# A change to a kernel

A Trainium2 kernel in raw Bass. Each change is traced through the code before it is run; then its result is given, and at the end why.

## The inputs

The reference program's inputs, by name, type and shape:

~~~text
x: float32 [8, 256, 256]
ctx_768: float32 [8, 120, 192]
L0_xattn_W_proj: float32 [192, 256]
L0_xattn_b_proj: float32 [256]
L0_xattn_g_state: float32 [256]
L0_xattn_beta_state: float32 [256]
L0_xattn_g_input: float32 [256]
L0_xattn_beta_input: float32 [256]
L0_xattn_g_out: float32 [256]
L0_xattn_beta_out: float32 [256]
L0_xattn_W_u: float32 [512, 256]
L0_xattn_b_u: float32 [256]
L0_xattn_W_r: float32 [512, 256]
L0_xattn_b_r: float32 [256]
L0_xattn_W_n: float32 [512, 256]
L0_xattn_b_n: float32 [256]
L1_xattn_ln1_g: float32 [256]
L1_xattn_ln1_b: float32 [256]
L1_xattn_a1_Wq: float32 [256, 1024]
L1_xattn_a1_Wk: float32 [256, 1024]
L1_xattn_a1_Wv: float32 [256, 1024]
L1_xattn_a1_Wo: float32 [1024, 256]
L1_xattn_a1_bo: float32 [256]
L1_xattn_ln2_g: float32 [256]
L1_xattn_ln2_b: float32 [256]
L1_xattn_a2_Wq: float32 [256, 1024]
L1_xattn_a2_Wk: float32 [192, 1024]
L1_xattn_a2_Wv: float32 [192, 1024]
L1_xattn_a2_Wo: float32 [1024, 256]
L1_xattn_a2_bo: float32 [256]
L1_xattn_ln3_g: float32 [256]
L1_xattn_ln3_b: float32 [256]
L1_xattn_ff_Wp: float32 [256, 2048]
L1_xattn_ff_bp: float32 [2048]
L1_xattn_ff_Wo: float32 [1024, 256]
L1_xattn_ff_bo: float32 [256]
~~~

## The kernel

This version passes the check below. Parts that the changes do not touch are left out, as marked.

~~~python
from collections import namedtuple
from contextlib import ExitStack
import concourse.bass as bass
from concourse import mybir
F32 = mybir.dt.float32
F32R = mybir.dt.float32r
ALU = mybir.AluOpType
ACT = mybir.ActivationFunctionType
AX = mybir.AxisListType
B, S, D = 8, 256, 256
SC, DC = 120, 192
HEADS, DH = 16, 64
PAIRS = HEADS // 2
FF = 1024
KT = D // 128
NT = S // 128
EPS = 1e-5
L0B = 2
L0T = L0B * NT
# ... lines 20 to 22 left out
VW = 3 * DH
# ... lines 24 to 33 left out
KTILES = {"L0_xattn_W_proj": 2, "L0_xattn_W_r": 4, "L0_xattn_W_u": 4, "L0_xattn_W_n": 4,
          "L1_xattn_a1_Wq": 2, "L1_xattn_a1_Wk": 2, "L1_xattn_a1_Wv": 2, "L1_xattn_a1_Wo": PAIRS,
          "L1_xattn_a2_Wq": 2, "L1_xattn_a2_Wk": 2, "L1_xattn_a2_Wv": 2, "L1_xattn_a2_Wo": PAIRS,
          "L1_xattn_ff_Wp": 2, "L1_xattn_ff_Wo": FF // 128}
NCOL = {w: D if w.startswith("L0") or w.endswith("Wo") else 2 * FF if w.endswith("Wp") else HEADS * DH for w in KTILES}
# ... lines 39 to 65 left out
Phase = namedtuple("Phase", "n cols gamma beta bias wo")
A1 = Phase(1, S, "L1_xattn_ln1_g", "L1_xattn_ln1_b", "L1_xattn_a1_bo", "L1_xattn_a1_Wo")
A2 = Phase(2, SC, "L1_xattn_ln2_g", "L1_xattn_ln2_b", "L1_xattn_a2_bo", "L1_xattn_a2_Wo")
FFN = Phase(3, 0, "L1_xattn_ln3_g", "L1_xattn_ln3_b", "L1_xattn_ff_bo", "L1_xattn_ff_Wo")
STEPS = 2 * B * PAIRS
def phase_of(b):
    return (A1, A2, FFN)[b // B]
def products_until(b, g):
    if b < B:
        return PAIRS * b + g + 1
    return PAIRS * B + 6 * (b - B) + (2, 2, 3, 3, 5, 5, 6, 6)[g]
def key_product(b, c):
    return PAIRS * B + 6 * (b - B) + (1, 4)[c]
def query_product(b, c):
    return PAIRS * B + 6 * (b - B) + (2, 3, 5, 6)[c]
# ... lines 81 to 86 left out
def build(nc, x, ctx_p, weights, params, rows, ident_in, x1_dram, x2_dram, x3_dram, out):
    es = ExitStack()
    with es:
        def sb(name, shape, dt=F32, where=es):
            return where.enter_context(nc.sbuf_tensor(name, shape, dt))
# ... lines 92 to 98 left out
        ident = sb("ident", [128, 128])
# ... lines 100 to 109 left out
        ones = sb("ones", [128, S])
# ... lines 111 to 157 left out
            keep = sb("l0_keep", [128, KT, L0T * 128], where=l0)
            cand = sb("l0_cand", [128, KT, L0T * 128], where=l0)
            x1o = sb("l0_out", [128, L0T, D], where=l0)
        with ExitStack() as l1:
            xin = sb("x_in", [128, NT, D], where=l1)
            xhat = sb("xhat", [128, NT, D], where=l1)
            hf = xhat
            xb = sb("x_plus_bias", [128, 2, NT, D], where=l1)
            hh = sb("hT_hi", [128, 2, KT, S], F32R, where=l1)
            hl = sb("hT_lo", [128, 2, KT, S], F32R, where=l1)
            xo = sb("x_out", [128, NT, D], where=l1)
            with ExitStack() as att:
                qkh = sb("qkT_hi", [128, PAIRS, 2, S], F32R, where=att)
                qkl = sb("qkT_lo", [128, PAIRS, 2, S], F32R, where=att)
                vh = sb("v_hi", [128, NT, PAIRS * VW], F32R, where=att)
                vl = sb("v_lo", [128, NT, PAIRS * VW], F32R, where=att)
                p = sb("p", [128, 2, 2, NT * S], where=att)
                pTh = sb("pT_hi", [128, 2, 2, NT * S], F32R, where=att)
                pTl = sb("pT_lo", [128, 2, 2, NT * S], F32R, where=att)
# ... lines 177 to 184 stand in the diff
                cin = sb("ctx_in", [SC, D], where=att)
                ch = sb("cT_hi", [128, KT, SC], F32R, where=att)
                cl = sb("cT_lo", [128, SC], F32R, where=att)
            kdh = qkh[:, :, 1, 0:2 * SC]
            kdl = qkl[:, :, 1, 0:2 * SC]
            gl = p[:, 0, 0, :].rearrange("p (a n) -> p a n", a=2)
            fu = p[:, 0, 1, :].rearrange("p (a n) -> p a n", a=2)
            fh = qkh[:, :, 0, :]
            fl = qkl[:, :, 0, :]
        bank = [es.enter_context(nc.psum_tensor(f"bank{i}", [128, 512], F32)) for i in range(8)]
        consts_in = sem("consts_in")
        passed = sem("passed")
        neg_half_ready = sem("neg_half_ready")
        half_b_ready = sem("half_b_ready")
        zeros_ready = sem("zeros_ready")
        staged = [sem(f"weights_staged{i}") for i in range(STAGES)]
        w_hi_ready = sem("w_hi_ready")
        w_ready = sem("w_ready")
        z = {n: sem("l0_" + n) for n in (
            "x_in0", "x_in1", "c_in0", "c_in1", "rows_in", "xT", "cT", "xT_full", "xT_hi", "xT_split", "cT_hi", "cT_split", "stats",
            "rstd", "xhat", "tokT", "tok", "tokT_hi", "tokT_split", "tok_full", "tok_hi", "tok_split", "scores",
            "negmax", "exp", "pT", "pT_hi", "pT_split", "routed", "rstats", "rrstd", "rhat", "psT", "ps_full",
            "ps_hi", "ps_split", "inT", "in_full", "in_hi", "in_split", "gate_r", "tanh_r", "rps", "rps_hi",
            "rps_split", "gate_u", "tanh_u", "kept", "gate_n", "cand", "new_step", "new", "new_tok", "ostats", "orstd",
            "ohat", "scaled", "out", "stored")}
# ... lines 210 to 218 stand in the diff
        def load_weights(sp, first, last):
            for n in range(first, last):
                if n >= STAGES:
                    sp.wait_ge(w_ready, n - STAGES + 1)
                for c, col, width, at, twice in UNITS[n].src:
                    dst, src, done = stage[:, n % STAGES, at:at + width], weights[c][:, col:col + width], staged[n % STAGES]
                    if twice:
                        sp.dma_start(dst[0:RC, :], src[0:RC, :]).then_inc(done, 16)
                        sp.dma_start(dst[RC:2 * RC, :], src[0:RC, :]).then_inc(done, 16)
                    else:
                        sp.dma_start(dst, src).then_inc(done, 16)
        def unit_of(buf, n):
            u = UNITS[n]
            part = buf[:, u.at:u.at + u.width].rearrange("p (a n) -> p a n", a=2)
            return part[:, :, u.half * HALF:(u.half + 1) * HALF]
        def weights_hi(act, n):
            act.wait_ge(staged[n % STAGES], staged_until(n))
            src, dst = stage[:, n % STAGES, :].rearrange("p (a n) -> p a n", a=2), unit_of(WH, n)
            if UNITS[n].scaled:
                nc.scalar.mul(dst, src, DH ** -0.5).then_inc(w_hi_ready, 1)
            else:
                nc.scalar.copy(dst, src).then_inc(w_hi_ready, 1)
        def weights_lo(dve, n):
# ... lines 242 to 244 left out
            if UNITS[n].scaled:
                nc.vector.scalar_tensor_tensor(out=dst, in0=src, scalar=DH ** -0.5, in1=hi,
                                               op0=ALU.mult, op1=ALU.subtract).then_inc(w_ready, 1)
# ... lines 248 to 266 left out
        def k_src(b, c, e):
            return k_bank(b, c)[e * DH:(e + 1) * DH, 0:4 * SC].rearrange("p (g n) -> p g n", g=4)
        def k_dst(buf, c, e):
            return buf[e * DH:(e + 1) * DH, 4 * c:4 * c + 4, e * SC:(e + 1) * SC]
# ... lines 271 to 276 left out
        def score_bank(G, e):
            return bank[(2 * G + e) % 3 if G < STEPS // 2 else G % 3]
        def scores_at(G, e, t):
            if G < STEPS // 2:
                return score_bank(G, e)[:, t * S:(t + 1) * S]
            return score_bank(G, e)[:, t * S + e * SC:t * S + (e + 1) * SC]
        def cols_of(G):
            return S if G < STEPS // 2 else SC
# ... lines 285 to 288 left out
        def _(sp):
            for a in (z, y):
                sp.sem_inc(a["stored"], 16)
            def batches(dram, first, n):
                return dram[bass.ds(first, n), :, :].rearrange("b (t p) d -> p (b t) d", p=128)
            def load_x(it):
                if it >= 2:
                    sp.wait_ge(z["xT"], it - 1)
                    sp.wait_ge(z["xhat"], it - 1)
                sp.dma_start(x0[:, it % 2, :, :], batches(x, it * L0B, L0B)).then_inc(z[f"x_in{it % 2}"], 16)
            def load_c(it):
                if it >= 2:
                    sp.wait_ge(z["cT"], it - 1)
                csrc = ctx_p[bass.ds(it * L0B, L0B), :, :].rearrange("b s d -> s b d")
                sp.dma_start(c0[:, it % 2, :, 0:DC], csrc[:, :, 0:DC]).then_inc(z[f"c_in{it % 2}"], 16)
                sp.dma_start(c0[:, it % 2, :, DC:D], csrc[:, :, 128:DC]).then_inc(z[f"c_in{it % 2}"], 16)
            def store_first(it):
                sp.wait_ge(z["out"], it + 1)
                sp.dma_start(batches(x1_dram, it * L0B, L0B), x1o[:, :, :]).then_inc(z["stored"], 16)
            load_c(0)
            sp.dma_start(ident[:, :], ident_in).then_inc(consts_in, 16)
            load_x(0)
            sp.dma_start(pp[:, :], params).then_inc(consts_in, 16)
            load_weights(sp, 0, 1)
            for i in range(len(ROWS)):
                sp.dma_start(row(ROWS[i]), rows[i:i + 1, :].partition_broadcast(128)).then_inc(z["rows_in"], 16)
            load_weights(sp, 1, STAGES)
            load_x(1)
            load_c(1)
            load_weights(sp, STAGES, 12 - STAGES)
# ... lines 319 to 322 left out
            load_weights(sp, 12 - STAGES, 12)
            for it in range(NI):
                store_first(it)
            sp.wait_ge(z["stored"], 16 * (NI + 1))
            source = (x1_dram, x2_dram, x3_dram)
            result = (x2_dram, x3_dram, out)
            def load(b):
                if b >= 1:
                    sp.wait_ge(y["xb"], b)
                    sp.wait_ge(y["xhat"], b * NT)
                if b >= B:
                    sp.wait_ge(y["stored"], 16 * (b - B + 2))
                sp.dma_start(xin[:, :, :], batches(source[b // B], b % B, 1)).then_inc(y["in"], 16)
            def load_context(b):
                if b > B:
                    sp.wait_ge(y["cT"], b - B)
                csrc = ctx_p[bass.ds(b - B, 1), :, :].rearrange("b s d -> (b s) d")
                sp.dma_start(cin[:, 0:DC], csrc[:, 0:DC]).then_inc(y["c_in"], 16)
                sp.dma_start(cin[:, DC:D], csrc[:, 128:DC]).then_inc(y["c_in"], 16)
# ... lines 342 to 365 stand in the diff
            nc.gpsimd.memset(neg_half[:, :], -0.5).then_inc(neg_half_ready, 1)
            pool.wait_ge(neg_half_ready, 1)
            def scale_and_shift(inv, var, shift, nm, stats, done, it):
                pool.wait_ge(stats, it + 1)
                nc.gpsimd.tensor_tensor(inv[:, :], var[:, :], neg_half[:, :], ALU.pow).then_inc(done, 1)
                pool.wait_ge(done, 2 * it + 1)
                nc.gpsimd.tensor_tensor(shift[:, :], nm[:, :], inv[:, :], ALU.mult).then_inc(done, 1)
            def state_scale(it):
                scale_and_shift(rstdx, vx, nmrx, negmx, z["stats"], z["rstd"], it)
            def full_xT(it):
                pool.wait_ge(z["xT_split"], it + 1)
                if it >= 2:
                    pool.wait_ge(z["kept"], it - 1)
                nc.gpsimd.tensor_tensor(xTf[:, it % 2, :, :], xTh[:, :, :].bitcast(F32), xTl[:, :, :].bitcast(F32),
                                        ALU.add).then_inc(z["xT_full"], 1)
            def gain_out(it):
                pool.wait_ge(z["ohat"], it + 1)
                if it == 0:
                    pool.wait_ge(z["rows_in"], 16 * len(ROWS))
                nc.gpsimd.tensor_tensor(x1o[:, :, :], x1o[:, :, :],
                                        row("L0_xattn_g_out").unsqueeze(1).broadcast_to([128, L0T, D]),
                                        ALU.mult).then_inc(z["scaled"], 1)
                pool.wait_ge(z["scaled"], it + 1)
                nc.gpsimd.tensor_tensor(x1o[:, :, :], x1o[:, :, :],
                                        row("L0_xattn_beta_out").unsqueeze(1).broadcast_to([128, L0T, D]),
# ... lines 391 to 404 left out
                if it >= 1:
                    gain_out(it - 1)
            state_scale(0)
            full_xT(0)
            routed_scale(0)
            for it in range(NI):
                first_layer(it)
            out_scale(NI - 1)
            gain_out(NI - 1)
            nc.gpsimd.memset(ones[:, :], 1.0).then_inc(neg_half_ready, 1)
            pool.wait_ge(neg_half_ready, 2)
            def inverse_std(b):
                pool.wait_ge(y["stats"], (b + 1) * 3 * NT)
                nc.gpsimd.tensor_tensor(rstd[:, 0:NT], mv[:, 0:NT, 1], neg_half[:, 0:NT], ALU.pow
                                        ).then_inc(y["rstd"], 1)
            def add_bias(b):
                pool.wait_ge(y["in"], (b + 1) * 16)
                if b >= 2:
                    pool.wait_ge(y["out"], b - 1)
# ... lines 424 to 435 stand in the diff
                pool.wait_ge(y["o_hi"], G + 1)
                nc.gpsimd.tensor_tensor(ol[:, G % PAIRS, :], of[:, :], oh[:, G % PAIRS, :].bitcast(F32),
# ... lines 438 to 444 stand in the diff
                    add_bias(b + 1)
                if G >= 1:
                    split_o(G - 1)
            inverse_std(0)
            add_bias(0)
            for G in range(STEPS):
                step(G)
            for b in range(2 * B, 3 * B):
                if b == 2 * B:
                    split_o(STEPS - 1)
                if b + 1 < 3 * B:
                    inverse_std(b + 1)
                    add_bias(b + 1)
        @block.scalar
        def _(act):
            act.wait_ge(consts_in, 16 * 2)
            iu = KT * PCOLS.index("L0_xattn_b_u")
            nc.scalar.mul(half_b[:, :], pp[:, iu:iu + 2 * KT], 0.5).then_inc(half_b_ready, 1)
            act.wait_ge(half_b_ready, 1)
            def hi_xT(it):
# ... lines 465 to 467 left out
                for kt in range(KT):
                    nc.scalar.copy(xTh[:, kt, :], bank[(5, 0)[kt]][:, :]).then_inc(z["xT_hi"], 1)
            def hi_context(it):
                act.wait_ge(z["cT"], it + 1)
                nc.scalar.copy(cTh[:, :, :], first_c()).then_inc(z["cT_hi"], 1)
# ... lines 473 to 478 left out
            def hi_tokens(it):
                act.wait_ge(z["tok_full"], it + 1)
                nc.scalar.copy(tkh[:, :, :], tkf[:, :, :]).then_inc(z["tok_hi"], 1)
# ... lines 482 to 487 left out
            def hi_pT(it):
                act.wait_ge(z["pT"], it + 1)
                nc.scalar.copy(pTh0[:, :], bank[2][0:SC, :]).then_inc(z["pT_hi"], 1)
            def state_gains(it):
# ... lines 492 to 496 left out
                for kt in range(KT):
                    act.wait_ge(z["ps_full"], KT * it + kt + 1)
                    nc.scalar.copy(psh[:, kt, :], psf[:, kt, :]).then_inc(z["ps_hi"], 1)
            def routed_gains(it):
# ... lines 501 to 505 left out
                for kt in range(KT):
                    act.wait_ge(z["in_full"], KT * it + kt + 1)
                    nc.scalar.copy(inh[:, kt, :], inf[:, kt, :]).then_inc(z["in_hi"], 1)
# ... lines 509 to 583 left out
            normalise_out(NI - 1)
            def prepare(b):
                act.wait_ge(y["h_full"], (b + 1) * KT)
                nc.scalar.copy(hh[:, b % 2, :, :], hf[:, :, :]).then_inc(y["h_hi"], 1)
            def round_context(b):
                act.wait_ge(y["cT"], b - B + 1)
                nc.scalar.copy(ch[:, :, :], c_src()).then_inc(y["cT_hi"], 1)
            def softmax_pair(G):
                cols = cols_of(G)
                for e in range(2):
                    act.wait_ge(y["negmax"], 2 * G + e + 1)
                    for t in range(NT):
                        last = nc.scalar.activation(p[:, G % 2, e, t * cols:(t + 1) * cols],
                                                    scores_at(G, e, t), ACT.Exp,
                                                    bias=negmax[:, G % 2, t, e:e + 1],
                                                    accum_out=expsum[:, G % 2, t, e:e + 1])
                    last.then_inc(y["exp"], 1)
            def round_pT(G):
                r, n = (128, NT * S) if cols_of(G) == S else (SC, S)
# ... lines 603 to 611 stand in the diff
            def round_keys(b, c):
                act.wait_ge(y["qk"], key_product(b, c))
                for e in range(2):
                    last = nc.scalar.copy(k_dst(kdh, c, e), k_src(b, c, e))
                last.then_inc(y["qk_hi"], 1)
            def round_queries(b, c):
                act.wait_ge(y["qk"], query_product(b, c))
                nc.scalar.copy(qkh[:, 2 * c:2 * c + 2, 0, :], q_src(b, c)).then_inc(y["qk_hi"], 1)
            def round_values(b, c):
                act.wait_ge(y["v"], value_product(b, c))
                nc.scalar.copy(v_dst(vh, b, c), v_src(b, c)).then_inc(y["v_hi"], 1)
            def step_self(G):
                b, i = divmod(G, PAIRS)
                turn = b == B - 1
                if i == 4:
                    round_values(b, 1)
                if i == 5:
                    round_values(b, 3)
                if i == 6:
                    if turn:
                        round_queries(B, 0)
                    else:
                        round_values(b + 1, 0)
                if i == 7:
                    round_values(b + 1, 0 if turn else 2)
                round_pT(G)
                softmax_pair(G + 1)
                if i == 3:
                    prepare(b + 1)
                if i <= 4:
                    round_self(b, i + 3)
                elif not turn:
                    round_self(b + 1, i - 5)
                elif i == 5:
                    round_keys(B, 0)
                elif i == 6:
                    round_queries(B, 1)
                if b == 0 and i in (0, 2, 4):
                    weights_hi(act, 9 + i // 2)
                if turn and i <= 2:
# ... lines 652 to 659 stand in the diff
                if i == 4 and more:
                    round_context(b + 1)
                if i == 5 and more:
                    round_keys(b + 1, 0)
                if i == 6 and more:
                    round_values(b + 1, 0)
                round_pT(G)
                if G + 1 < STEPS:
                    softmax_pair(G + 1)
                if i == 3:
                    prepare(b + 1)
                if i == 0:
                    round_keys(b, 1)
                if i in (1, 2):
                    round_queries(b, i + 1)
                if i == 3:
                    round_values(b, 1)
                if i in (5, 6) and more:
                    round_queries(b + 1, i - 5)
                if b == B and i in (3, 4):
                    act.wait_ge(y["wo"], B)
# ... lines 681 to 687 stand in the diff
                    act.wait_ge(y["up"], it * 8 + j + 1)
                    if 8 * it + j >= 2:
                        act.wait_ge(y["glu"], it * 8 + j - 1)
                    nc.scalar.activation(gl[:, j % 2, :], bank[j % 4][:, S:2 * S], ACT.Gelu,
                                         bias=pp[:, NPC - 8 + j:NPC - 7 + j]).then_inc(y["gelu"], 1)
# ... lines 693 to 699 stand in the diff
                    prepare(b + 1)
            def round_f(it, j):
                act.wait_ge(y["glu"], it * 8 + j + 1)
                if it >= 1:
                    act.wait_ge(y["down"], 8 * (it - 1) + j + 1)
                nc.scalar.copy(fh[:, j, :], fu[:, j % 2, :]).then_inc(y["f_hi"], 1)
            act.wait_ge(z["out"], NI)
            weights_hi(act, 8)
            round_context(B)
            prepare(0)
            round_self(0, 0)
            round_values(0, 0)
            round_self(0, 1)
            softmax_pair(0)
            round_values(0, 2)
            round_self(0, 2)
            for G in range(STEPS // 2):
                step_self(G)
            for G in range(STEPS // 2, STEPS):
# ... lines 719 to 722 left out
        def _(dve):
# ... lines 724 to 734 left out
            def normalise(dst, src, stat, inv, n, done):
                for t in range(n):
                    nc.vector.tensor_scalar(dst(t), src(t), stat[:, t, 0:1], inv[:, t:t + 1],
                                            ALU.subtract, ALU.mult).then_inc(done, 1)
# ... lines 739 to 751 left out
            def state_stats(it):
# ... lines 753 to 756 left out
                nc.vector.tensor_scalar(negmx[:, :], mvx[:, :, 0], -1.0, None, ALU.mult)
# ... lines 758 to 776 left out
            def full_tokens(it):
# ... lines 778 to 780 left out
                nc.vector.tensor_tensor(tkf[:, :, :], bank[4][0:SC, :].rearrange("p (b n) -> p b n", b=L0B),
                                        row("L0_xattn_b_proj")[0:SC].unsqueeze(1).broadcast_to([SC, L0B, D]),
# ... lines 783 to 787 left out
            def max_first(it):
# ... lines 789 to 792 left out
                nc.vector.tensor_scalar(nms0[:, :], nm0[:, :], D ** -0.5, None, ALU.mult).then_inc(z["negmax"], 1)
            def lo_pT(it):
                dve.wait_ge(z["pT_hi"], it + 1)
# ... lines 796 to 809 left out
            def routed_stats(it):
                nonlocal steps
                dve.wait_ge(z["exp"], it + 1)
                nc.vector.scalar_tensor_tensor(out=e2[:, :], in0=sum0[:, :], scalar=EPS, in1=sum0[:, :],
                                               op0=ALU.mult, op1=ALU.mult)
# ... lines 815 to 818 left out
                nc.vector.tensor_scalar(negm2[:, :], mv2[:, :, 0], -1.0, None, ALU.mult)
                nc.vector.tensor_tensor(ve2[:, :], mv2[:, :, 1], e2[:, :], ALU.add).then_inc(z["rstats"], 1)
            def out_stats(it):
# ... lines 822 to 825 left out
                nc.vector.tensor_scalar(negm[:, :], mv[:, :, 0], -1.0, None, ALU.mult)
                nc.vector.tensor_scalar(ve[:, :], mv[:, :, 1], 4.0 * EPS, None, ALU.add).then_inc(z["ostats"], 1)
            def first_layer(it):
# ... lines 829 to 838 left out
                for m in range(KT):
                    dve.wait_ge(z["tanh_r"], it * KT + m + 1)
                    nc.vector.scalar_tensor_tensor(out=tr[:, m, :], in0=tr[:, m, :], scalar=1.0, in1=psf[:, m, :],
                                                   op0=ALU.add, op1=ALU.mult).then_inc(z["rps"], 1)
                if front:
                    lo_tokens(it + 1)
                for m in range(KT):
                    dve.wait_ge(z["rps_hi"], it * KT + m + 1)
                    nc.vector.scalar_tensor_tensor(out=rpl[:, m, :], in0=tr[:, m, :], scalar=0.5,
                                                   in1=rph[:, m, :].bitcast(F32), op0=ALU.mult,
# ... lines 849 to 854 left out
                for m in range(KT):
                    dve.wait_ge(z["tanh_u"], it * KT + m + 1)
                    last = nc.vector.scalar_tensor_tensor(out=keep[:, m, :], in0=tu[:, m, :], scalar=-1.0,
                                                          in1=xTf[:, it % 2, m, :], op0=ALU.add, op1=ALU.mult)
# ... lines 859 to 868 left out
                for m in range(KT):
                    dve.wait_ge(z["cand"], it * KT + m + 1)
                    nc.vector.scalar_tensor_tensor(out=cand[:, m, :], in0=tu[:, m, :], scalar=1.0, in1=cand[:, m, :],
                                                   op0=ALU.add, op1=ALU.mult).then_inc(z["new_step"], 1)
# ... lines 873 to 894 left out
            def prepare_stats(b):
                dve.wait_ge(y["in"], 16 * (b + 1))
                statistics(lambda t: xin[:, t, :], mv, NT, y["stats"], b * 3 * NT)
            def prepare_xhat(b):
                dve.wait_ge(y["rstd"], b + 1)
                normalise(lambda t: xhat[:, t, :], lambda t: xin[:, t, :], mv, rstd, NT, y["xhat"])
            def prepare_full(b, bk):
                dve.wait_ge(y["hT"], b + 1)
                for kt in range(KT):
                    nc.vector.tensor_scalar(hf[:, kt, :], bank[bk][:, kt * S:(kt + 1) * S],
                                            pcol(phase_of(b).gamma, kt), pcol(phase_of(b).beta, kt), ALU.mult, ALU.add
# ... lines 906 to 908 left out
                nc.vector.tensor_tensor(hl[:, b % 2, :, :], hf[:, :, :], hh[:, b % 2, :, :].bitcast(F32),
                                        ALU.subtract).then_inc(y["h_split"], 1)
            def context_low(b):
                dve.wait_ge(y["cT_hi"], b - B + 1)
                nc.vector.tensor_tensor(cl[:, :], c_src()[:, 0, :], ch[:, 0, :].bitcast(F32), ALU.subtract)
                nc.vector.tensor_tensor(ch[RC:2 * RC, 1, :], c_src()[RC:2 * RC, 1, :],
                                        ch[RC:2 * RC, 1, :].bitcast(F32), ALU.subtract).then_inc(y["cT_lo"], 1)
            def row_max(G):
                dve.wait_ge(y["scores"], G + 1)
                if cols_of(G) == S:
                    for e in range(2):
                        nc.vector.tensor_reduce(negmax[:, G % 2, :, e],
                                                score_bank(G, e)[:, :].rearrange("p (t n) -> p t n", t=NT),
                                                AX.X, ALU.max, negate=True).then_inc(y["negmax"], 1)
                else:
                    nc.vector.tensor_reduce(
                        negmax[:, G % 2, :, :],
                        score_bank(G, 0)[:, :].rearrange("p (t n) -> p t n", t=NT)[:, :, 0:2 * SC]
                        .rearrange("p t (e n) -> p t e n", e=2), AX.X, ALU.max, negate=True
# ... lines 928 to 934 stand in the diff
                for e in range(2):
                    dve.wait_ge(y["pT_hi"], 2 * G + e + 1)
                    nc.vector.tensor_tensor(pTl[0:r, G % 2, e, 0:n], bank[4 + e][0:r, 0:n],
# ... lines 938 to 947 stand in the diff
                if b < 2 * B:
                    dve.wait_ge(y["wo"], b + 1)
                else:
                    dve.wait_ge(y["down"], 8 * (b - 2 * B + 1))
                for t in range(NT):
                    acc = bank[7][:, t * D:(t + 1) * D] if b < 2 * B else bank[7 - t][:, 0:D]
                    last = nc.vector.tensor_tensor(xo[:, t, :], acc, xb[:, b % 2, t, :], ALU.add)
                last.then_inc(y["out"], 1)
            def self_low(b, g):
                dve.wait_ge(y["qk_hi"], products_until(b, g))
                nc.vector.tensor_tensor(qkl[:, g, :, :], qk_src(), qkh[:, g, :, :].bitcast(F32),
                                        ALU.subtract).then_inc(y["qk_lo"], 1)
            def keys_low(b, c):
                dve.wait_ge(y["qk_hi"], key_product(b, c))
                for e in range(2):
                    last = nc.vector.tensor_tensor(k_dst(kdl, c, e), k_src(b, c, e), k_dst(kdh, c, e).bitcast(F32),
                                                   ALU.subtract)
                last.then_inc(y["qk_lo"], 1)
            def queries_low(b, c):
# ... lines 967 to 974 left out
            def step_self(G):
                b, i = divmod(G, PAIRS)
# ... lines 977 to 1019 left out
            def step_cross(G):
                b, i = divmod(G, PAIRS)
                more = b + 1 < 2 * B
                inverse_sums(G)
                if G + 1 < STEPS:
# ... lines 1025 to 1057 left out
            def zero_keys(c, read):
                dve.wait_ge(y["scores"], read)
                for k_ in (kdh, kdl):
                    nc.vector.memset(k_[0:DH, 4 * c:4 * c + 4, SC:2 * SC].bitcast(F32), 0.0)
                    last = nc.vector.memset(k_[DH:128, 4 * c:4 * c + 4, 0:SC].bitcast(F32), 0.0)
# ... lines 1063 to 1067 left out
            def feed_forward(b):
                it = b - 2 * B
                for j in range(FF // 128):
                    dve.wait_ge(y["gelu"], it * 8 + j + 1)
                    if 8 * it + j >= 2:
                        dve.wait_ge(y["f_lo"], it * 8 + j - 1)
                    nc.vector.scalar_tensor_tensor(out=fu[:, j % 2, :], in0=bank[j % 4][:, 0:S],
                                                   scalar=pp[:, NPC - 16 + j:NPC - 15 + j], in1=gl[:, j % 2, :],
                                                   op0=ALU.add, op1=ALU.mult).then_inc(y["glu"], 1)
                    if j >= 1:
                        f_low(it, j - 1)
                    if it == 0 and j == 1:
                        normalise_o(STEPS - 1)
# ... lines 1081 to 1096 left out
            for v_ in (vh, vl):
                for pr in range(PAIRS):
                    last = nc.vector.memset(v_[:, :, pr * VW + DH:pr * VW + 2 * DH].bitcast(F32), 0.0)
# ... lines 1100 to 1111 left out
            for G in range(STEPS // 2):
                step_self(G)
            for G in range(STEPS // 2, STEPS):
# ... lines 1115 to 1118 left out
        def _(pe):
# ... lines 1120 to 1133 left out
            def first_xT(it):
# ... lines 1135 to 1137 left out
                for t in range(L0T):
                    for kt in range(KT):
                        last = nc.tensor.transpose(bank[(5, 0)[kt]][:, t * 128:(t + 1) * 128],
                                                   x0[:, it % 2, t, kt * 128:(kt + 1) * 128], ident[:, :])
                last.then_inc(z["xT"], 1)
            def first_cT(it):
# ... lines 1144 to 1146 left out
                for c in range(L0B):
                    for kt in range(KT):
                        last = nc.tensor.transpose(bank[4][:, kt * 256 + c * SC:kt * 256 + (c + 1) * SC],
                                                   c0[:, it % 2, c, kt * 128:(kt + 1) * 128], ident[0:SC, 0:SC])
# ... lines 1151 to 1166 left out
            def first_scores(it):
# ... lines 1168 to 1171 left out
                for t in range(L0T):
                    tt, cc = slice(t * 128, (t + 1) * 128), slice(t // NT * SC, (t // NT + 1) * SC)
# ... lines 1174 to 1177 left out
            def first_pT(it):
                pe.wait_ge(z["exp"], it + 1)
                for t in range(L0T):
                    last = nc.tensor.transpose(bank[2][0:SC, t * 128:(t + 1) * 128], p0[:, t, :], ident[:, :])
                last.then_inc(z["pT"], 1)
            def first_routed(it):
# ... lines 1184 to 1189 left out
                for t in range(L0T):
                    tt = slice(t * 128, (t + 1) * 128)
                    last = product(bank[(1, 3)[t // 2]][:, t % 2 * D:(t % 2 + 1) * D],
                                   [((pTh0[:, tt], pTl0[:, tt]), (tkh[:, t // NT, :], tkl[:, t // NT, :]))])
                last.then_inc(z["routed"], 1)
            def state_T(it):
# ... lines 1196 to 1199 left out
                for t in range(L0T):
                    for kt in range(KT):
                        last = nc.tensor.transpose(bank[(5, 0)[kt]][:, t * 128:(t + 1) * 128],
                                                   xh0[:, t, kt * 128:(kt + 1) * 128], ident[:, :])
                last.then_inc(z["psT"], 1)
            def routed_T(it):
                pe.wait_ge(z["rhat"], it + 1)
                for t in range(L0T):
                    for kt in range(KT):
                        last = nc.tensor.transpose(bank[(1, 3)[kt]][:, t * 128:(t + 1) * 128],
                                                   rt[:, t, kt * 128:(kt + 1) * 128], ident[:, :])
                last.then_inc(z["inT"], 1)
            def new_T(it):
                pe.wait_ge(z["new"], KT * (it + 1))
                pe.wait_ge(z["in_full"], KT * min(it + 2, NI))
                for t in range(L0T):
                    for kt in range(KT):
                        last = nc.tensor.transpose(
                            bank[(1, 3)[t // 2]][:, t % 2 * D + kt * 128:t % 2 * D + (kt + 1) * 128],
                            cand[:, kt, t * 128:(t + 1) * 128], ident[:, :])
# ... lines 1220 to 1280 left out
            def prepare(b, bk):
                pe.wait_ge(y["xhat"], NT * (b + 1))
                for t in range(NT):
                    for kt in range(KT):
                        last = nc.tensor.transpose(bank[bk][:, kt * S + t * 128:kt * S + (t + 1) * 128],
                                                   xhat[:, t, kt * 128:(kt + 1) * 128], ident[:, :])
                last.then_inc(y["hT"], 1)
            def context(b):
                pe.wait_ge(y["c_in"], 32 * (b - B + 1))
                for kt in range(KT):
                    last = nc.tensor.transpose(bank[7][:, kt * 256:kt * 256 + SC], cin[:, kt * 128:(kt + 1) * 128],
                                               ident[0:SC, 0:SC])
                last.then_inc(y["cT"], 1)
            def scores(G):
                b, g = divmod(G, PAIRS)
                if 1 <= G < STEPS // 2:
                    pe.wait_ge(y["exp"], 2 * G - 1)
                if G >= STEPS // 2:
                    pe.wait_ge(y["exp"], max(STEPS, 2 * G - 4))
# ... lines 1300 to 1302 left out
                for t in range(NT):
                    tt = slice(t * 128, (t + 1) * 128)
                    if b < B:
                        for n, (lhs, rhs) in enumerate(((qkh, qkh), (qkh, qkl), (qkl, qkh))):
                            for e in range(2):
                                pr = slice(e * DH, (e + 1) * DH)
                                last = nc.tensor.matmul(score_bank(G, e)[:, t * S:(t + 1) * S],
                                                        lhs[pr, g, 0, tt], rhs[pr, g, 1, :],
                                                        start=(n == 0), stop=(n == 2))
                    else:
                        last = product(score_bank(G, 0)[:, t * S:t * S + 2 * SC],
                                       [((qkh[:, g, 0, tt], qkl[:, g, 0, tt]), (kdh[:, g, :], kdl[:, g, :]))])
                last.then_inc(y["scores"], 1)
            def transpose_p(G):
                cols = cols_of(G)
                for e in range(2):
                    pe.wait_ge(y["exp"], 2 * G + e + 1)
                    if G >= 1:
                        pe.wait_ge(y["pT_lo"], 2 * G + e - 1)
                    for t in range(NT):
                        for j in range(NT if cols == S else 1):
                            n = min(cols, 128)
                            last = nc.tensor.transpose(bank[4 + e][0:n, j * S + t * 128:j * S + (t + 1) * 128],
                                                       p[:, G % 2, e, t * cols + j * 128:t * cols + j * 128 + n],
                                                       ident[:, :])
                    last.then_inc(y["pT"], 1)
            def weighted_values(G):
# ... lines 1330 to 1342 stand in the diff
                        vc = slice(g * VW + e * DH, g * VW + e * DH + 128)
                        pc = slice(j * S, (j + 1) * S)
                        terms.append(((vh[0:r, j, vc], vl[0:r, j, vc]), (pTh[0:r, G % 2, e, pc], pTl[0:r, G % 2, e, pc])))
                pe.wait_ge(y["pT_lo"], 2 * G + 2)
                pe.wait_ge(y["v_lo"], values_until(b, g))
                product(bank[6][:, 0:S], terms).then_inc(y["o"], 1)
            def project_out(b, first, last_g):
                if first == 0:
                    if b == 2 * B - 1:
                        pe.wait_ge(y["h_full"], KT * (b + 2))
                    else:
                        pe.wait_ge(y["v_lo"], values_until(b + 1, 0))
                    if b % B == 0:
                        pe.wait_ge(w_ready, 12 if b == 0 else 20)
                for g in range(first, last_g):
                    pe.wait_ge(y["o_lo"], b * PAIRS + g + 1)
                    for t in range(NT):
                        tt = slice(t * 128, (t + 1) * 128)
                        wh, wl = wcols(phase_of(b).wo, g, 0, D)
# ... lines 1362 to 1364 left out
                        last = nc.tensor.matmul(dst, ol[:, g, tt], wh, start=False,
                                                stop=(g == PAIRS - 1 and t == NT - 1))
                if last_g == PAIRS:
                    last.then_inc(y["wo"], 1)
            def hidden(b):
                return [(hh[:, b % 2, kt, :], hl[:, b % 2, kt, :]) for kt in range(KT)]
            def project_self(b, g):
                pe.wait_ge(y["h_split"], b + 1)
                if PAIRS * b + g >= 1:
                    pe.wait_ge(y["qk_lo"], PAIRS * b + g)
# ... lines 1375 to 1377 left out
                for i, w in enumerate((A1W + "q", A1W + "k")):
                    last = product(bank[3][:, i * S:(i + 1) * S],
# ... lines 1380 to 1415 left out
            def project_queries(b, c):
# ... lines 1417 to 1424 left out
                for g in range(2):
                    last = product(q_bank(b, c)[:, g * S:(g + 1) * S],
                                   [(wcols(A2W + "q", kt, (2 * c + g) * 128, 128), h[kt]) for kt in range(KT)])
                last.then_inc(y["qk"], 1)
            def step_self(G):
                b, i = divmod(G, PAIRS)
# ... lines 1431 to 1464 left out
            def step_cross(G):
                b, i = divmod(G, PAIRS)
                more = b + 1 < 2 * B
                if G + 1 < STEPS:
# ... lines 1469 to 1497 left out
            def feed_forward(b):
# ... lines 1499 to 1502 left out
                for j in range(FF // 128):
                    if 8 * it + j >= 4:
                        pe.wait_ge(y["glu"], it * 8 + j - 3)
                    for i in range(2):
                        last = product(bank[j % 4][:, i * S:(i + 1) * S],
                                       [(wcols("L1_xattn_ff_Wp", kt, i * FF + j * 128, 128), hidden(b)[kt])
                                        for kt in range(KT)])
                    last.then_inc(y["up"], 1)
                    if it == 0 and j == 1:
                        weighted_values(STEPS - 1)
# ... lines 1513 to 1523 left out
            def down(it, j):
                pe.wait_ge(y["f_lo"], it * 8 + j + 1)
                for t in range(NT):
# ... lines 1527 to 1543 left out
            for G in range(STEPS // 2):
                step_self(G)
            for G in range(STEPS // 2, STEPS):
# ... lines 1547 to 1549 left out
def kernel(**inputs):
# ... lines 1551 to 1582 left out
    aps = [nc.dram_tensor(n, v.shape, _mybir.dt.float32, kind="ExternalInput").ap() for n, v in arrays.items()]
    mid = [nc.dram_tensor(f"x{i}_dram", (B, S, D), _mybir.dt.float32, kind="Internal").ap() for i in (1, 2, 3)]
    out = nc.dram_tensor("out_0_dram", (B, S, D), _mybir.dt.float32, kind="ExternalOutput").ap()
    build(nc, *aps, *mid, out)
    return _run(nc, [arrays], core_ids=[0]).results[0]["out_0_dram"]
~~~

## The check

Each version is built for the chip and then run in the instruction-level simulator with its race detector on. The run must end, and the outputs must be finite and agree with the reference within bounds. A version can fail by a data race, a semaphore race, a deadlock, NaN or inf, wrong values, a read of memory that it has not written, or a refusal by the build. The simulator fills memory that was never written with NaN and refuses most reads of bytes that still belong to an earlier tile.

## Change 1, to the kernel above

~~~diff
--- before.py
+++ after.py
@@ -177,8 +177,7 @@
                 negmax = sb("negmax", [128, 2, NT, 2], where=att)
                 expsum = sb("expsum", [128, 2, NT, 2], where=att)
                 rs = sb("rsum", [128, 2, NT * 2], where=att)
-                rsw = sb("rsum_wide", [128, 2, NT, 2 * DH], where=att)
-                rT = sb("rsumT", [128, S], where=att)
+                rT = sb("rsumT", [128, 2, S], where=att)
                 of = sb("oT", [128, S], where=att)
                 oh = sb("oT_hi", [128, PAIRS, S], F32R, where=att)
                 ol = sb("oT_lo", [128, PAIRS, S], F32R, where=att)
@@ -210,9 +209,10 @@
         y = {n: sem("l1_" + n) for n in (
             "in", "xb", "stats", "rstd", "xhat", "hT", "h_full", "h_hi", "h_split", "out", "stored", "c_in", "cT",
             "cT_hi", "cT_lo", "qk", "qk_hi", "qk_lo", "v", "v_hi", "v_lo", "scores", "negmax", "exp", "rsum",
-            "rsum_wide", "pT", "pT_hi", "pT_lo", "o", "rT_copied", "o_norm", "o_hi", "o_lo", "wo", "up", "gelu", "glu",
+            "rsum_row0", "rsum_row1", "rT", "pT", "pT_hi", "pT_lo", "o", "o_norm", "o_hi", "o_lo", "wo", "up", "gelu", "glu",
             "f_hi", "f_lo", "down")}
         NI = B // L0B
+        sums_dram = nc.dram_tensor("rsums_dram", (2, 2, S), F32, kind="Internal").ap()
         def wcols(name, kt, lo_col, n):
             a = AT[name] + kt * NCOL[name] + lo_col
             return WH[:, a:a + n], WL[:, a:a + n]
@@ -342,24 +342,48 @@
             def store(b):
                 sp.wait_ge(y["out"], b + 1)
                 sp.dma_start(batches(result[b // B], b % B, 1), xo[:, :, :]).then_inc(y["stored"], 16)
+            def send_sums(G):
+                sp.wait_ge(y["rsum"], G + 1)
+                if G >= 2:
+                    sp.wait_ge(y["rT"], 32 * (G - 1))
+                sp.dma_start(sums_dram[G % 2, :, :].rearrange("e (q t) -> q e t", t=NT),
+                             rs[:, G % 2, :].rearrange("q (e t) -> q e t", e=2)).then_inc(y[f"rsum_row{G % 2}"], 16)
+            def spread_sums(G):
+                sp.wait_ge(y[f"rsum_row{G % 2}"], 16 * (G // 2 + 1))
+                if G >= 2:
+                    sp.wait_ge(y["o_norm"], G - 1)
+                for e in range(2):
+                    sp.dma_start(rT[e * DH:(e + 1) * DH, G % 2, :], sums_dram[G % 2, e:e + 1, :].partition_broadcast(DH)
+                                 ).then_inc(y["rT"], 16)
             load(0)
             load_context(B)
             load(1)
-            load(2)
-            for b in range(3 * B):
-                if b + 3 < 3 * B:
-                    load(b + 3)
+            for G in range(STEPS):
+                b, i = divmod(G, PAIRS)
+                send_sums(G)
+                if G >= 1:
+                    spread_sums(G - 1)
+                if i == 3 and b >= 1:
+                    store(b - 1)
+                if i == 4:
+                    load(b + 2)
+                if i == 5 and B < b + 2 < 2 * B:
+                    load_context(b + 2)
+                if b == 1 and i < 4:
+                    load_weights(sp, 12 + i, 13 + i)
+                if b == B - 1 and i >= 2 and i < 6:
+                    load_weights(sp, 14 + i, 15 + i)
+                if b == B + 1 and i < 4:
+                    load_weights(sp, 20 + i, 21 + i)
+                if b == 2 * B - 1 and i in (6, 7):
+                    load_weights(sp, 18 + i, 19 + i)
+            sp.wait_ge(y["rT"], 32 * (STEPS - 1))
+            spread_sums(STEPS - 1)
+            store(2 * B - 1)
+            for b in range(2 * B, 3 * B):
+                if b + 2 < 3 * B:
+                    load(b + 2)
                 store(b)
-                if B < b + 3 < 2 * B:
-                    load_context(b + 3)
-                if b == 0:
-                    load_weights(sp, 12, 16)
-                if b == 6:
-                    load_weights(sp, 16, 20)
-                if b == 8:
-                    load_weights(sp, 20, 24)
-                if b == 14:
-                    load_weights(sp, 24, 26)
             sp.wait_ge(y["stored"], 16 * (3 * B + 1))
         @block.gpsimd
         def _(pool):
@@ -424,12 +448,6 @@
                 nc.gpsimd.tensor_tensor(xb[:, b % 2, :, :], xin[:, :, :],
                                         row(phase_of(b).bias).unsqueeze(1).broadcast_to([128, NT, D]),
                                         ALU.add).then_inc(y["xb"], 1)
-            def widen_sums(G):
-                pool.wait_ge(y["rsum"], G + 1)
-                nc.gpsimd.tensor_tensor(rsw[:, G % 2, :, :].rearrange("p t (e d) -> p (t e) d", e=2),
-                                        rs[:, G % 2, :].unsqueeze(2).broadcast_to([128, NT * 2, DH]),
-                                        ones[:, :].rearrange("p (n d) -> p n d", d=DH), ALU.mult
-                                        ).then_inc(y["rsum_wide"], 1)
             def split_o(G):
                 pool.wait_ge(y["o_norm"], G + 1)
                 nc.gpsimd.tensor_tensor(oh[:, G % PAIRS, :], of[:, :], ones[:, :], ALU.mult).then_inc(y["o_hi"], 1)
@@ -438,7 +456,6 @@
                                         ALU.subtract).then_inc(y["o_lo"], 1)
             def step(G):
                 b, i = divmod(G, PAIRS)
-                widen_sums(G)
                 if i == 0:
                     inverse_std(b + 1)
                 if i == 3:
@@ -603,9 +620,6 @@
                 for e in range(2):
                     act.wait_ge(y["pT"], 2 * G + e + 1)
                     nc.scalar.copy(pTh[0:r, G % 2, e, 0:n], bank[4 + e][0:r, 0:n]).then_inc(y["pT_hi"], 1)
-            def copy_rT(G):
-                act.wait_ge(y["o"], G + 1)
-                nc.scalar.copy(rT[:, :], bank[6][:, S:2 * S]).then_inc(y["rT_copied"], 1)
             def round_self(b, g):
                 act.wait_ge(y["qk"], products_until(b, g))
                 nc.scalar.copy(qkh[:, g, :, :], qk_src()).then_inc(y["qk_hi"], 1)
@@ -652,8 +666,6 @@
                     weights_hi(act, 12 + i)
                 if turn and i >= 5:
                     weights_hi(act, 10 + i)
-                if G >= 1:
-                    copy_rT(G - 1)
             def step_cross(G):
                 b, i = divmod(G, PAIRS)
                 more = b + 1 < 2 * B
@@ -681,7 +693,6 @@
                     weights_hi(act, 15 + i)
                 if not more and i >= 3:
                     weights_hi(act, 17 + i)
-                copy_rT(G - 1)
             def feed_forward(b):
                 it = b - 2 * B
                 for j in range(FF // 128):
@@ -693,7 +704,6 @@
                     if j >= 1:
                         round_f(it, j - 1)
                     if j == 1 and it == 0:
-                        copy_rT(STEPS - 1)
                         weights_hi(act, 25)
                 round_f(it, FF // 128 - 1)
                 if b + 1 < 3 * B:
@@ -928,7 +938,9 @@
                     ).then_inc(y["negmax"], 2)
             def inverse_sums(G):
                 dve.wait_ge(y["exp"], 2 * G + 2)
-                nc.vector.reciprocal(rs[:, G % 2, :], expsum[:, G % 2, :, :].rearrange("p t e -> p (t e)")
+                if G >= 2:
+                    dve.wait_ge(y[f"rsum_row{G % 2}"], 16 * (G // 2))
+                nc.vector.reciprocal(rs[:, G % 2, :].rearrange("p (e t) -> p e t", e=2), expsum[:, G % 2, :, :].rearrange("p t e -> p e t")
                                      ).then_inc(y["rsum"], 1)
             def pT_low(G):
                 r, n = (128, NT * S) if cols_of(G) == S else (SC, S)
@@ -938,10 +950,13 @@
                                             pTh[0:r, G % 2, e, 0:n].bitcast(F32),
                                             ALU.subtract).then_inc(y["pT_lo"], 1)
             def normalise_o(G):
-                dve.wait_ge(y["rT_copied"], G + 1)
+                dve.wait_ge(y["rT"], 32 * (G + 1))
+                dve.wait_ge(y["o"], G + 1)
                 if G >= 1:
                     dve.wait_ge(y["o_lo"], G)
-                nc.vector.tensor_tensor(of[:, :], bank[6][:, 0:S], rT[:, :], ALU.mult).then_inc(y["o_norm"], 1)
+                nc.vector.tensor_tensor(of[:, :].rearrange("p (t q) -> p t q", t=NT),
+                                        bank[6][:, 0:S].rearrange("p (t q) -> p t q", t=NT),
+                                        rT[:, G % 2, :].rearrange("p (q t) -> p t q", t=NT), ALU.mult).then_inc(y["o_norm"], 1)
             def residual(b):
                 dve.wait_ge(y["xb"], b + 1)
                 dve.wait_ge(y["stored"], 16 * (b + 1))
@@ -1330,13 +1345,10 @@
                 b, g = divmod(G, PAIRS)
                 cols = cols_of(G)
                 r = min(cols, 128)
-                pe.wait_ge(y["rsum_wide"], G + 1)
                 if G == 0:
                     pe.wait_ge(zeros_ready, 1)
                 if G >= 1:
                     pe.wait_ge(y["o_norm"], G)
-                for t in range(NT):
-                    nc.tensor.transpose(bank[6][:, S + t * 128:S + (t + 1) * 128], rsw[:, G % 2, t, :], ident[:, :])
                 terms = []
                 for e in range(2):
                     for j in range(NT if cols == S else 1):
~~~

### Trace

1. The hunks in order.
- SBUF: `rsw` goes; `rT` becomes `[128, 2, S]`.
- Semaphores: `rsum_wide` and `rT_copied` go; `rsum_row0`, `rsum_row1` and `rT` come. DRAM scratch `rsums_dram` (2, 2, 256) is added.
- SP: `send_sums` and `spread_sums` are added, and loads, stores, context and weights are spread over a per-G loop.
- Pool: `widen_sums` and its call go.
- ACT: `copy_rT` and its three calls go.
- DVE: `inverse_sums` gets a wait and an (e t) layout; `normalise_o` waits on `rT` and `o` and reads `rT` strided.
- PE: `weighted_values` loses the `rsum_wide` wait and two transposes.

2. Space and names. `rsw` freed 2·2·128·4 = 2048 B and `rT` grows by 1024 B, so SBUF shrinks. One semaphore more in total. No printed line still uses `rsw`, `rsum_wide` or `rT_copied`.

3. Layout. `rs[q, e*2+t] = 1/expsum[q, t, e]`. The send writes `sums_dram[e, q*2+t]` through "e (q t) -> q e t"; both sides are [128, 2, 2] with an 8-byte contiguous run. The spread puts row e on partitions 64e..64e+63. `normalise_o` reads `(q t) -> p t q`, so column t*128+q gets the inverse sum of query t*128+q. Bank 6 holds the same column order, because `transpose_p` writes at `j * S + t * 128`. Head e is on partitions 64e.. since `vc` starts at `g*VW + e*DH` and the middle DH columns are zeroed. The values match the old `p t (e d)` layout.

4. Legality. The DMAs touch only SBUF and DRAM, with no cast, issued from SP. `partition_broadcast(DH)` of a one-row slice is the form used for `rows`; a source may repeat. The DVE op has one PSUM input and one SBUF input. The reciprocal has equal [128, 2, 2] shapes.

5. Is the scratch row reused too soon? `send_sums(2)` waits for `rT` 32, which is both DMAs of `spread_sums(0)`. At G=64 it waits for 2016 = 32·63; spreads 0..62 are issued by then, so the count is exact. At G=127 it waits for 4032, spreads 0..125. Closed by `sp.wait_ge(y["rT"], 32 * (G - 1))`.

6. Can increments of two spreads mix under `rT`? The Trainium skill's DMA page warns that two DMAs in flight on one semaphore can satisfy a wait early. DVE waits for 32(G+1). `spread_sums(G+1)` is issued only after `send_sums(G+2)` has seen 32(G+1). The last is guarded by `sp.wait_ge(y["rT"], 32 * (STEPS - 1))`. The two DMAs inside one spread are awaited by their sum, so no mix remains.

7. `rsum_row`: send(5) brings row1 to 48 and spread(5) waits for 16·3 = 48; send(7) is issued later. DVE writes `rs` slot 1 for G=7 after 16·3 = 48, which is send(5) complete. At G=2 the wait is 16, send(0). RAW through DRAM and WAR on `rs` are both ordered.

8. `rT` slot: spread(G) waits for `o_norm` G-1, that is normalise_o(G-2), the slot's last reader. For G=2 this is 1.

9. Removed waits. ACT `copy_rT` waited on `o`. Did this guard `pTh`? round_pT(G) overwrites what weighted_values(G-2) read. It still waits for `pT` of G, a PE transpose. The DVE tail and `feed_forward` show weighted values one step late, so G-2 precedes that transpose, and matmuls complete in program order. `expsum[(G+1)%2]` is protected by `negmax` of G+1, after inverse_sums(G-1) on DVE. `vh` rewrites wait on a PE value product. DVE now has its own `y["o"]` wait for bank 6. Bank 6 loses its second reader and writer.

10. Can SP block the loop that feeds it? normalise_o(G-1) needs spread(G-1), which sits behind send(G), so inverse_sums(G) must come first on DVE. `step_cross` prints it first; `step_self` on DVE is left out.

11. `store(b-1)` at i=3 needs residual(b-1). Pool's add_bias(b+1) at i=3 waits for `out` b before split_o(8b+2), and normalise_o(8b+3) waits for that `o_lo`. So in the passing code residual(b-1) precedes normalise_o(8b+3) on DVE. SP has already issued spread(8b+2). No cycle.

12. `load(b+2)` at i=4 needs `xb` b+2 (Pool, i=3) and `xhat` of b+1. ACT's `prepare(b+1)` at i=3 precedes softmax_pair(8b+5), so `h_full` precedes exp(8b+5) and inverse_sums(8b+5); only spread(8b+4) is unissued then. This closes. At b=15 it loads 17, with `stored` 176 = 11·16, store(9), long done.

13. `load_context(b+2)` at i=5 waits for `cT` b+2-B. For b=8 that is 2, context(9), which ACT needs at the start of step i=4. Contexts 9 to 15 come from b=7..13; all are covered once.

14. Weights. The value of `STAGES` is not printed. The old load of 12..15 after b=0 would have stalled SP until b=7 for a depth of 3, so the depth is at least 4; take 4. Units 12..15 at b=1 wait for w_ready 9..12; units 9, 10, 11 are converted in b=0. Units 16, 17, 18 at b=7, i=2, 3, 4 wait for 13, 14, 15, whose ACT parts are at i=0, 1, 2. Unit 19 at i=5 waits for 16, and unit 15 is `weights_hi(act, 10 + i)` at the end of ACT's step i=5. This is the tight one.

15. Followed at G=61: SP has issued send(61) and spread(60), then waits. ACT step 61 needs no later spread. If DVE's `weights_lo(15)` stands in its step 61, or before normalise_o(61) in step 62, SP goes on. If it stands after normalise_o(61), that waits for spread(61) behind SP: a deadlock. The DVE lines are left out. ACT's order suggests the same step, but no line shows it.

16. Units 20..23 at b=9 wait for 17..20, and `project_out` of b=8 already demands 20. Units 24, 25 at b=15, i=6, 7 wait for 21 and 22, whose ACT parts are at i=3, 4. Both have slack.

17. Tail. spread(127) is issued after `rT` 4064, and normalise_o(127) runs at j=1 of the first feed-forward. store(15) then needs residual(15), which needs nothing more from SP. load(18) waits for `xb` 18 and `xhat` 36 during block 16, served by load(17). Stores 0..14, 15, 16..23 are 24, and the end waits for 16·25, which fits the initial 16.

18. Weighing. The data path and each reused slot are ordered by printed waits. The riskiest new access is the DRAM scratch row rewritten each second step, closed by `sp.wait_ge(y["rT"], 32 * (G - 1))`. What remains open is a deadlock at G=61 over unit 19, or an unusual DVE order in `step_self`. The forecast is a pass, with D as the likeliest alternative.

Verdict before the run: it passes the check (chance of passing: 77 in 100).

### Result

The version passed the check. It also gave the right result on a Trainium2 chip.

## Why change 1 passed

A near version failed with a semaphore race:

~~~text
SemaphoreRace: SP (I-134) waits for semaphore $195 l1_rsum_row >= 16, which can be met by SP (I-130) (incremented it to 16) and also by SP (I-132) (incremented it to 32): on hardware the wait may pass after either.
~~~

From that version to this one:

~~~diff
--- before.py
+++ after.py
@@ -210,5 +210,5 @@
             "in", "xb", "stats", "rstd", "xhat", "hT", "h_full", "h_hi", "h_split", "out", "stored", "c_in", "cT",
             "cT_hi", "cT_lo", "qk", "qk_hi", "qk_lo", "v", "v_hi", "v_lo", "scores", "negmax", "exp", "rsum",
-            "rsum_row", "rT", "pT", "pT_hi", "pT_lo", "o", "o_norm", "o_hi", "o_lo", "wo", "up", "gelu", "glu",
+            "rsum_row0", "rsum_row1", "rT", "pT", "pT_hi", "pT_lo", "o", "o_norm", "o_hi", "o_lo", "wo", "up", "gelu", "glu",
             "f_hi", "f_lo", "down")}
         NI = B // L0B
@@ -348,7 +348,7 @@
                     sp.wait_ge(y["rT"], 32 * (G - 1))
                 sp.dma_start(sums_dram[G % 2, :, :].rearrange("e (q t) -> q e t", t=NT),
-                             rs[:, G % 2, :].rearrange("q (e t) -> q e t", e=2)).then_inc(y["rsum_row"], 16)
+                             rs[:, G % 2, :].rearrange("q (e t) -> q e t", e=2)).then_inc(y[f"rsum_row{G % 2}"], 16)
             def spread_sums(G):
-                sp.wait_ge(y["rsum_row"], 16 * (G + 1))
+                sp.wait_ge(y[f"rsum_row{G % 2}"], 16 * (G // 2 + 1))
                 if G >= 2:
                     sp.wait_ge(y["o_norm"], G - 1)
@@ -378,4 +378,5 @@
                 if b == 2 * B - 1 and i in (6, 7):
                     load_weights(sp, 18 + i, 19 + i)
+            sp.wait_ge(y["rT"], 32 * (STEPS - 1))
             spread_sums(STEPS - 1)
             store(2 * B - 1)
@@ -939,5 +940,5 @@
                 dve.wait_ge(y["exp"], 2 * G + 2)
                 if G >= 2:
-                    dve.wait_ge(y["rsum_row"], 16 * (G - 1))
+                    dve.wait_ge(y[f"rsum_row{G % 2}"], 16 * (G // 2))
                 nc.vector.reciprocal(rs[:, G % 2, :].rearrange("p (e t) -> p e t", e=2), expsum[:, G % 2, :, :].rearrange("p t e -> p e t")
                                      ).then_inc(y["rsum"], 1)
~~~

The easiest place to break is the completion count of `send_sums`. SP runs `send_sums(G)` and then `spread_sums(G - 1)`, so a second send can be in flight while SP waits for the first. The near version counted both on one semaphore: its wait for `l1_rsum_row` >= 16 could be met by I-130 or by I-132, which took it to 32. These are likely `send_sums(0)` and `send_sums(1)`, with I-134 the wait in `spread_sums(0)`.

Here the increment is `y[f"rsum_row{G % 2}"]` and the wait is `16 * (G // 2 + 1)`. The next send of the same parity, G+2, is issued only after spread G has waited, so one send per semaphore is in flight. The DVE wait `16 * (G // 2)` follows the same split.

On `y["rT"]`, `send_sums` waits `32 * (G - 1)` before a further spread. No send stands between `spread_sums(STEPS - 2)` and the last spread, so `sp.wait_ge(y["rT"], 32 * (STEPS - 1))` takes that part.

The rule is in the message, and the Trainium skill's DMA page gives its ground: two DMAs in flight must not share a semaphore when a wait counts only the earlier one, since engine completions of the later one can fill the count.

The trace in hindsight. The forecast was right. Steps 6 and 7 decided it. Step 7 recounts: sends 1, 3, 5 give row1 48, spread(5) waits for 16·3, and send(7) comes later. Step 5 says "At G=64 it waits for 2016 = 32·63; spreads 0..62 are issued by then", which is 63 spreads and exact; at G=127, 32·126 = 4032 is right too.

Steps 10, 14 and 15 rested on left-out lines: DVE's `step_self`, and `STAGES` taken as 4. The pass settles in the simulator that no deadlock arises at G=61 over unit 19, and the correct chip run agrees. Step 9's argument on `pTh` leaned on unprinted PE order; the race detector found nothing there.

To carry over. When small DMAs are pipelined one step ahead on a queue, check for each completion wait whether a later DMA on the same semaphore can be in flight before the DMAs that the wait counts have completed, and check the last trip after the loop, where the wait made by the next send is missing.
